# A change to a kernel

A Trainium2 kernel in Tile for eight cores. Each change is traced through the code before it is run; then its result is given, and at the end why.

## The inputs

From the reference program:

~~~python
kernel_name = 'mk_decoder_postln_d1_seqx_r2_952c42'
~~~

The reference program's inputs, by name, type and shape, before any split over the cores:

~~~text
x: bfloat16 [16, 512, 512]
ctx_1024: bfloat16 [16, 512, 512]
L0_attn_Wqkv: bfloat16 [1536, 512]
L0_attn_Wout: bfloat16 [512, 512]
L0_attn_Wgate: bfloat16 [512, 512]
L0_attn_bgate: bfloat16 [512]
L0_attn_decay_param: bfloat16 [16]
L0_ffn_w_gate: bfloat16 [1536, 512]
L0_ffn_w_up: bfloat16 [1536, 512]
L0_ffn_w_down: bfloat16 [512, 1536]
~~~

## The kernel

This version passes the check below.

~~~python
import numpy as np
import ml_dtypes
import concourse.bass as bass
import concourse.tile as tile
from concourse import mybir
from concourse.libnrt import (
    TRN2_NUM_CORES_PER_NODE,
    PhysicalAddress,
    get_dma_mask_from_physical,
    logical_to_physical_core_id,
)
BF = mybir.dt.bfloat16
F32 = mybir.dt.float32
I16 = mybir.dt.int16
U16 = mybir.dt.uint16
ALU = mybir.AluOpType
ACT = mybir.ActivationFunctionType
AX = mybir.AxisListType
NODE = TRN2_NUM_CORES_PER_NODE
PIECES = tuple((i, 1) for i in range(8))
GROUPS = [list(range(8))]
QMAX = 32767.0
def input_shard_spec():
    ax = ("core_a", "core_b", "hbm")
    return {
        "x": (ax, None, None),
        "ctx_1024": (ax, None, None),
        "L0_ffn_w_gate": (ax, None),
        "L0_ffn_w_up": (ax, None),
        "L0_ffn_w_down": (None, ax),
    }
def _plan(node):
    phys = [logical_to_physical_core_id(lg, node, trn_type="TRN2") for lg in range(NODE)]
    return {phys[lg]: (lg % 8, phys[lg - lg % 8]) for lg in range(NODE)}
def _consts():
    ident = np.eye(128, dtype=np.float32)
    p = np.arange(128)
    bones = (p[:, None] // 32 == p[None, :] // 32).astype(np.float32)
    lt = np.zeros((128, 4, 128), np.float32)
    for d in range(4):
        e = p[None, :] + 128 * d - p[:, None]
        lt[:, d, :] = np.where(e >= 0, 0.9 ** np.maximum(e, 0), 0.0)
    return np.concatenate([ident, bones, lt.reshape(128, 512)], axis=1)
def kernel(tc, ins, outs):
    nc = tc.nc
    v, s, g, pe, sy = nc.vector, nc.scalar, nc.gpsimd, nc.tensor, nc.sync
    x, ctx = ins["x"], ins["ctx_1024"]
    wqkv, wout, wgate = ins["L0_attn_Wqkv"], ins["L0_attn_Wout"], ins["L0_attn_Wgate"]
    bgate, decp = ins["L0_attn_bgate"], ins["L0_attn_decay_param"]
    fg, fu, fd = ins["L0_ffn_w_gate"], ins["L0_ffn_w_up"], ins["L0_ffn_w_down"]
    out = outs[0]
    cdram = nc.inline_tensor(_consts().astype(ml_dtypes.bfloat16), name="cbf")
    idf = nc.inline_tensor(np.eye(128, dtype=np.float32), name="cf32")
    wd_dram = nc.dram_tensor("wd_bounce", [192, 512], BF)
    gath = nc.dram_tensor("gath", [1024, 4096], BF)
    from contextlib import ExitStack
    es = ExitStack()
    with es:
        cp = es.enter_context(tc.sbuf_pool(name="const", bufs=1))
        ps_ = tc.psum_pool(name="psum", bufs=1)
        ps = ps_.__enter__()
        def mm_ps(name="mm"):
            return ps.tile([128, 512], F32, name=name, tag="mm", bufs=5)
        def tr_ps(shape, dt=BF):
            return ps.tile(shape, dt, name="trp", tag="tr", bufs=2)
        wp_ = tc.sbuf_pool(name="wts", bufs=1, side="right")
        W = wp_.__enter__()
        cb = cp.tile([128, 768], BF, name="cb")
        idn = cp.tile([128, 128], F32, name="idn")
        ones4 = cp.tile([4, 128], F32, name="ones4")
        mhalf = cp.tile([128, 8], F32, name="mhalf")
        x_tok = cp.tile([128, 8, 512], BF, name="x_tok")
        x2 = cp.tile([128, 8, 512], BF, name="x2")
        xq = W.tile([128, 4, 1024], BF, name="xq")
        eg = W.tile([128, 8, 768], BF, name="eg")
        eu = W.tile([128, 8, 768], BF, name="eu")
        ed = cp.tile([128, 6144], BF, name="ed")
        mg = W.tile([128, 768], BF, name="mg")
        mu = W.tile([128, 768], BF, name="mu")
        ap_ = tc.sbuf_pool(name="attn", bufs=1)
        A = ap_.__enter__()
        wq_nat = A.tile([128, 12, 512], BF, name="wq_nat")
        wg_nat = A.tile([128, 4, 512], BF, name="wg_nat")
        wo_nat = A.tile([128, 4, 512], BF, name="wo_nat")
        gu = A.tile([96, 4, 512], BF, name="gu")
        dn = A.tile([128, 4, 192], BF, name="dn")
        bg4 = A.tile([4, 128], BF, name="bg4")
        dc4 = A.tile([4, 4], BF, name="dc4")
        ct = A.tile([128, 8, 512], BF, name="ct")
        xr = x[:, :, :].flatten().rearrange("(t p f) -> p t f", p=128, f=512)
        wqr = wqkv[:, :].rearrange("(m p) f -> p m f", p=128)
        s.dma_start(out=cb[:], in_=cdram[:, :])
        sy.dma_start(out=x_tok[:, 0:4, :], in_=xr[:, 0:4, :])
        s.dma_start(out=dc4[:], in_=decp[:].rearrange("(m p) -> m p", p=4))
        s.dma_start(out=bg4[:], in_=bgate[:].rearrange("(m p) -> m p", p=128))
        sy.dma_start(out=wq_nat[:, 4:8, :], in_=wqr[:, 4:8, :])
        s.dma_start(out=gu[:, 0:2, :], in_=fg[:, :].rearrange("(t p) f -> p t f", p=96))
        s.dma_start(out=gu[:, 2:4, :], in_=fu[:, :].rearrange("(t p) f -> p t f", p=96))
        sy.dma_start(out=wq_nat[:, 8:12, :], in_=wqr[:, 8:12, :])
        sy.dma_start(out=wq_nat[:, 0:4, :], in_=wqr[:, 0:4, :])
        g.dma_start(out=idn[:], in_=idf[:, :])
        sy.dma_start(out=x_tok[:, 4:8, :], in_=xr[:, 4:8, :])
        sy.dma_start(out=dn[:], in_=fd[:, :].rearrange("(t p) f -> p t f", p=128))
        sy.dma_start(out=wg_nat[:], in_=wgate[:, :].rearrange("(m p) f -> p m f", p=128))
        sy.dma_start(out=wo_nat[:], in_=wout[:, :].rearrange("(m p) f -> p m f", p=128))
        g.dma_start(out=ct[:], in_=ctx[:, :, :].flatten().rearrange("(t p f) -> p t f", p=128, f=512))
        ident, bones, lt = cb[:, 0:128], cb[:, 128:256], cb[:, 256:768]
        s.preload_act_table_set("natural_log_exp_and_others")
        g.memset(ones4[:], 1.0)
        g.memset(mhalf[:], -0.5)
        LN6 = 13.815510557964274
        tiny = A.tile([128, 2], F32, name="tiny")
        g.memset(tiny[:, 0:1], 1e-30)
        g.memset(tiny[:, 1:2], LN6)
        onr = A.tile([1, 512], BF, name="onr")
        g.memset(onr[:], 1.0)
        c2t = ct
        for t in range(8):
            g.tensor_tensor(c2t[:, t, :], ct[:, t, :], ct[:, t, :], ALU.mult)
        xT = [A.tile([128, 4, 512], BF, name=f"xT{b}") for b in range(2)]
        wqT = A.tile([128, 12, 4, 128], BF, name="wqT")
        wgT = A.tile([128, 4, 4, 128], BF, name="wgT")
        woT = A.tile([128, 4, 4, 128], BF, name="woT")
        cols = A.tile([128, 8], F32, name="cols")
        dec = A.tile([128, 4], F32, name="dec")
        outT = [A.tile([128, 4, 512], BF, name=f"outT{b}") for b in range(2)]
        vT = [A.tile([128, 4, 512], BF, name=f"vT{b}") for b in range(2)]
        o2 = vT
        def cpy(eng, dst, src):
            if eng is s:
                s.copy(dst, src)
            else:
                v.tensor_copy(dst, src)
        def transpose_group(dst, srcs, eng):
            w = srcs[0].shape[0]
            pt = tr_ps([128, len(srcs) * w])
            for i, a in enumerate(srcs):
                pe.transpose(pt[:, i * w : (i + 1) * w], a, ident[0 : a.shape[0], 0 : a.shape[0]])
            cpy(eng, dst, pt[:])
        def do_xT(b, c2, eng):
            srcs = [x_tok[:, 4 * b + t, (2 * c2 + c) * 128 : (2 * c2 + c + 1) * 128] for c in range(2) for t in range(4)]
            transpose_group(xT[b][:, 2 * c2 : 2 * c2 + 2, :].rearrange("p a b -> p (a b)"), srcs, eng)
        def do_wT(dst, nat, m2, eng):
            srcs = [nat[:, m, c * 128 : (c + 1) * 128] for m in (2 * m2, 2 * m2 + 1) for c in range(4)]
            transpose_group(dst[:, 2 * m2 : 2 * m2 + 2].rearrange("p a b c -> p (a b c)"), srcs, eng)
        def do_wo(c2, eng):
            srcs = [wo_nat[:, o, (2 * c2 + c) * 128 : (2 * c2 + c + 1) * 128] for c in range(2) for o in range(4)]
            transpose_group(woT[:, 2 * c2 : 2 * c2 + 2].rearrange("p a b c -> p (a b c)"), srcs, eng)
        def do_cols():
            dcb = A.tile([4, 128], BF, name="dcb")
            g.tensor_copy(dcb[:].rearrange("p (a b) -> p a b", b=32), dc4[:].unsqueeze(2).to_broadcast([4, 4, 32]))
            pcol = tr_ps([128, 8])
            pe.transpose(pcol[:, 0:4], bg4[:], ident[0:4, 0:4])
            pe.transpose(pcol[:, 4:8], dcb[:], ident[0:4, 0:4])
            v.tensor_copy(cols[:], pcol[:])
            s.activation(dec[:], cols[:, 4:8], ACT.Exp, scale=-1.0)
            v.tensor_scalar(dec[:], dec[:], 1.0, None, ALU.add)
            v.reciprocal(dec[:], dec[:])
            v.tensor_scalar(dec[:], dec[:], 1e-8, None, ALU.max)
        def quant(src, P, n, dst):
            nb = n // 32
            mx = A.tile([P, nb], F32, name=f"mx{P}", bufs=2)
            rc = A.tile([P, nb], F32, name=f"rc{P}", bufs=2)
            wi = A.tile([P, n], I16, name=f"wi{P}", bufs=2)
            b3 = src.rearrange("p (a b) -> p a b", b=32)
            v.tensor_reduce(mx[:], b3, AX.X, ALU.max, apply_absolute_value=True)
            v.tensor_scalar(mx[:], mx[:], 1.0 / 7.0, 1e-12, ALU.mult, ALU.max)
            v.reciprocal(rc[:], mx[:])
            w3 = wi[:].rearrange("p (a b) -> p a b", b=32)
            v.tensor_tensor(w3, b3, rc[:].unsqueeze(2).to_broadcast([P, nb, 32]), ALU.mult)
            v.tensor_tensor(dst.rearrange("p (a b) -> p a b", b=32), w3, mx[:].unsqueeze(2).to_broadcast([P, nb, 32]), ALU.mult)
        guq = A.tile([96, 4, 512], BF, name="guq")
        dnq = A.tile([128, 768], BF, name="dnq")
        wdT = A.tile([96, 2, 512], BF, name="wdT")
        def do_gu(wsel, mine):
            pt = tr_ps([128, 4, 192])
            for c in range(4):
                for t in range(2):
                    pe.transpose(pt[:, c, t * 96 : (t + 1) * 96], guq[:, 2 * wsel + t, c * 128 : (c + 1) * 128], ident[0:96, 0:96])
            v.tensor_copy(
                mine[:].rearrange("p (i c k) -> p c i k", c=4, k=12),
                pt[:].rearrange("p c (i k) -> p c i k", k=12),
            )
        def do_dn():
            pt = tr_ps([96, 2, 512])
            for t in range(2):
                for h in range(4):
                    pe.transpose(pt[:, t, h * 128 : (h + 1) * 128], dnq[:, h * 192 + t * 96 : h * 192 + (t + 1) * 96], ident)
            v.tensor_copy(wdT[:], pt[:])
            sy.dma_start(out=wd_dram[:, :].rearrange("(t p) f -> p t f", p=96), in_=wdT[:])
        def proj(b, m):
            p_ = mm_ps()
            for c in range(4):
                pe.matmul(p_[:], wqT[:, m, c, :], xT[b][:, c, :], start=(c == 0), stop=(c == 3))
            return p_
        def phi(p_, nm):
            e = A.tile([128, 512], BF, name="e", bufs=3)
            r = A.tile([128, 512], BF, name="r", bufs=3)
            o = A.tile([128, 512], BF, name=nm, bufs=3)
            s.activation(e[:], p_[:], ACT.Exp)
            s.activation(r[:], p_[:], ACT.Relu)
            v.tensor_scalar(e[:], e[:], 1.0, None, ALU.min)
            v.tensor_tensor(o[:], e[:], r[:], ALU.add)
            return o
        def att_a(b, j, mid_pe=None):
            kT = phi(proj(b, 4 + j), "kT")
            pv = proj(b, 8 + j)
            s.copy(vT[b][:, j, :], pv[:])
            if mid_pe:
                mid_pe()
            qT = phi(proj(b, j), "qT")
            kv = A.tile([128, 512], BF, name="kv", bufs=2)
            rkv = A.tile([128, 512], BF, name="rkv", bufs=2)
            rks = A.tile([128, 512], BF, name="rks", bufs=2)
            qk = A.tile([128, 512], BF, name="qk", bufs=2)
            qr = A.tile([128, 512], BF, name="qr", bufs=3)
            db = dec[:, j : j + 1].to_broadcast([128, 512])
            v.tensor_tensor_scan(rks[:], db, kT[:], 0.0, ALU.mult, ALU.add)
            v.tensor_tensor(qk[:], qT[:], rks[:], ALU.mult)
            v.tensor_tensor(kv[:], kT[:], vT[b][:, j, :], ALU.mult)
            v.tensor_tensor_scan(rkv[:], db, kv[:], 0.0, ALU.mult, ALU.add)
            v.tensor_tensor(qr[:], qT[:], rkv[:], ALU.mult)
            return qk, qr
        def att_b(b, j, qk, qr):
            pd = ps.tile([128, 512], F32, name="pd", tag="pd", bufs=1)
            pe.matmul(pd[:], bones, qk[:], start=True, stop=True)
            ld = A.tile([128, 512], F32, name="ld", bufs=2)
            rd = A.tile([128, 512], BF, name="rd", bufs=2)
            s.activation(ld[:], pd[:], ACT.Ln, bias=tiny[:, 0:1])
            s.activation(ld[:], ld[:], ACT.Relu, bias=tiny[:, 1:2])
            s.activation(rd[:], ld[:], ACT.Exp, bias=tiny[:, 1:2], scale=-1.0)
            v.tensor_tensor(outT[b][:, j, :], rd[:], qr[:], ALU.mult)
        def gate(b, m):
            pg = mm_ps()
            for c in range(4):
                pe.matmul(pg[:], wgT[:, m, c, :], outT[b][:, c, :], start=(c == 0), stop=(c == 3))
            gt = A.tile([128, 512], BF, name="gt", bufs=3)
            s.activation(gt[:], pg[:], ACT.Sigmoid, bias=cols[:, m : m + 1])
            d = A.tile([128, 512], BF, name="d", bufs=2)
            v.tensor_tensor(d[:], outT[b][:, m, :], vT[b][:, m, :], ALU.subtract)
            v.tensor_tensor(d[:], d[:], gt[:], ALU.mult)
            v.tensor_tensor(o2[b][:, m, :], d[:], vT[b][:, m, :], ALU.add)
        def q_gu(t):
            quant(gu[:, t, :], 96, 512, guq[:, t, :])
        r1 = wq_nat
        def do_r1(T):
            t = T % 4
            pr = mm_ps()
            for d_ in range(t + 1):
                pe.matmul(pr[:], lt[:, d_ * 128 : (d_ + 1) * 128], c2t[:, T - d_, :], start=(d_ == 0), stop=(d_ == t))
            s.activation(r1[:, T, :], pr[:], ACT.Identity, bias=1.0)
        with tc.manual_schedule(engines={mybir.EngineType.Activation, mybir.EngineType.PE}):
            do_xT(0, 0, v)
            do_xT(0, 1, s)
            do_wT(wqT, wq_nat, 2, v)
            do_wT(wqT, wq_nat, 4, s)
            extra = {
                0: lambda: (do_wT(wqT, wq_nat, 3, v), do_wT(wqT, wq_nat, 5, s), do_wT(wqT, wq_nat, 1, v)),
                1: lambda: (do_xT(1, 0, s), do_xT(1, 1, v)),
                2: lambda: (do_wT(wgT, wg_nat, 0, s), do_r1(0), do_r1(1)),
                3: lambda: (do_wT(wgT, wg_nat, 1, s), do_r1(2), do_r1(3)),
                4: lambda: (do_wo(0, s), do_gu(0, mg), do_r1(4)),
                5: lambda: (do_wo(1, s), do_gu(1, mu), do_r1(5)),
                6: lambda: (do_dn(), do_r1(6), do_r1(7)),
            }
            pend = None
            for n in range(8):
                b, j = n // 4, n % 4
                if n == 0:
                    st_ = att_a(b, j, lambda: (do_cols(), do_wT(wqT, wq_nat, 0, v)))
                else:
                    st_ = att_a(b, j)
                if n < 4:
                    q_gu(n)
                if n == 4:
                    quant(dn[:].rearrange("p a b -> p (a b)"), 128, 768, dnq[:])
                if pend is not None:
                    att_b(*pend)
                if n in extra:
                    extra[n]()
                pend = (b, j) + st_
            gate_order = [(b, m) for b in range(2) for m in range(4)]
            att_b(*pend)
            s.preload_act_table_set("sigmoid_and_others")
            for b, m in gate_order:
                gate(b, m)
        with tc.collective(replica_groups=GROUPS, shared_outs=[eg[:], eu[:], ed[:]], sems=3) as cc:
            cc.remote_dma_broadcast_einops(eg[:], mg[:], remote_sem=cc.sems[0], repeat="R p f -> S p R f")
            cc.remote_dma_broadcast_einops(eu[:], mu[:], remote_sem=cc.sems[1], repeat="R p f -> S p R f")
            cc.remote_dma_broadcast_einops(
                ed[:], wd_dram[:, :].rearrange("(i k) f -> i (k f)", k=12), remote_sem=cc.sems[2], repeat="R i f -> S (R i) f"
            )
            cc.wait_inc(cc.sems[0], 16, acquire=[eg[:]])
            cc.wait_inc(cc.sems[1], 16, acquire=[eu[:]])
            cc.wait_inc(cc.sems[2], 16, acquire=[ed[:]])
        xm = cp.tile([128, 512], I16, name="xm")
        am2 = cp.tile([128, 2], F32, name="am2")
        RS = 512.0 ** -0.5
        for T in range(8):
            b, t = T // 4, T % 4
            py = mm_ps()
            for c in range(4):
                pe.matmul(py[:], o2[b][:, c, t * 128 : (t + 1) * 128], woT[:, c].rearrange("p a b -> p (a b)"), start=(c == 0), stop=False)
            pe.matmul(py[:], ident, x_tok[:, T, :], start=False, stop=True)
            def sm(nm, w=1):
                return A.tile([128, w], F32, name=nm, bufs=4)
            hs, hq, nm, nv, ee, rs, nb = [sm(n_) for n_ in ("hs", "hq", "nm", "nv", "ee", "rs", "nb")]
            junk = A.tile([128, 512], BF, name="junk", bufs=2)
            s.activation(junk[:], py[:], ACT.Copy, accum_out=hs[:])
            s.activation(junk[:], py[:], ACT.Square, scale=RS, accum_out=hq[:])
            v.tensor_scalar(nm[:], hs[:], -1.0 / 512.0, None, ALU.mult)
            v.scalar_tensor_tensor(nv[:], nm[:], nm[:], hq[:], ALU.mult, ALU.subtract)
            v.tensor_scalar(ee[:], nv[:], -1e-5, 1e-10, ALU.mult, ALU.add)
            y = A.tile([128, 512], F32, name="y", bufs=3)
            v.scalar_tensor_tensor(y[:], py[:], nm[:], r1[:, T, :], ALU.add, ALU.mult)
            st2, mv2 = sm("st2", 6), sm("mv2", 2)
            v.bn_stats(st2[:], y[:])
            v.bn_aggr(mv2[:], st2[:])
            v.tensor_tensor(ee[:], ee[:], mv2[:, 1:2], ALU.add)
            g.tensor_tensor(rs[:], ee[:], mhalf[:, 0:1], ALU.pow)
            v.scalar_tensor_tensor(nb[:], mv2[:, 0:1], -1.0, rs[:], ALU.mult, ALU.mult)
            s.activation(x2[:, T, :], y[:], ACT.Identity, bias=nb[:], scale=rs[:])
            if T == 7:
                v.tensor_reduce(am2[:, 0:1], xm[:].bitcast(BF), AX.X, ALU.max)
                v.tensor_reduce(am2[:, 1:2], x2[:, T, :], AX.X, ALU.max, apply_absolute_value=True)
            elif T == 0:
                v.tensor_scalar(xm[:], x2[:, T, :].bitcast(I16), 0x7FFF, None, ALU.bitwise_and)
            else:
                xa = A.tile([128, 512], I16, name="xa", bufs=2)
                v.tensor_scalar(xa[:], x2[:, T, :].bitcast(I16), 0x7FFF, None, ALU.bitwise_and)
                v.tensor_tensor(xm[:].bitcast(BF), xm[:].bitcast(BF), xa[:].bitcast(BF), ALU.max)
            if t % 2 == 1:
                pt = tr_ps([128, 4, 256])
                for c in range(4):
                    for t_ in range(2):
                        pe.transpose(pt[:, c, t_ * 128 : (t_ + 1) * 128], x2[:, T - 1 + t_, c * 128 : (c + 1) * 128], ident)
                cpy(v if T == 7 else s, xq[:, :, (T - 1) * 128 : (T + 1) * 128], pt[:])
        ap_.__exit__(None, None, None)
        ps_.__exit__(None, None, None)
        F = es.enter_context(tc.sbuf_pool(name="ffn", bufs=1))
        G = F.tile([128, 8, 12, 128], BF, name="G")
        U = F.tile([128, 8, 12, 128], BF, name="U")
        ps = es.enter_context(tc.psum_pool(name="psum2", bufs=1))
        def gmax(stat, n, nm):
            pt = ps.tile([n, 128], F32, name="gm", tag="sm", bufs=2)
            pe.transpose(pt[:], stat, idn[:])
            lm = cp.tile([n, 1], F32, name=f"lm{nm}")
            v.tensor_reduce(lm[:], pt[:], AX.X, ALU.max)
            al = cp.tile([n, 8], F32, name=f"al{nm}")
            with tc.collective(replica_groups=GROUPS, shared_outs=[al[:]], sems=1) as cc:
                inc = cc.remote_dma_broadcast_einops(al[:], lm[:], remote_sem=cc.sems[0], repeat="R p f -> S p (R f)")
                cc.wait_inc(cc.sems[0], inc, acquire=[al[:]])
            gm = cp.tile([n, 1], F32, name=f"gq{nm}")
            v.tensor_reduce(gm[:], al[:], AX.X, ALU.max)
            dg = cp.tile([n, n], F32, name=f"dg{nm}")
            v.tensor_scalar(dg[:], idn[0:n, 0:n], gm[:], None, ALU.mult)
            pb = ps.tile([128, n], F32, name="gb", tag="sm", bufs=2)
            pe.matmul(pb[:], ones4[0:n, :], dg[:], start=True, stop=True)
            return pb
        def scl(nm):
            return cp.tile([128, 1], F32, name=nm)
        mx2 = gmax(am2[:], 2, "x")
        sx, rx, t0 = scl("sx"), scl("rx"), scl("t0")
        v.tensor_reduce(t0[:], mx2[:], AX.X, ALU.max)
        v.tensor_scalar(sx[:], t0[:], 1.0 / QMAX, 1e-12, ALU.mult, ALU.max)
        v.reciprocal(rx[:], sx[:])
        fp1_ = tc.sbuf_pool(name="ffn1", bufs=1)
        F1 = fp1_.__enter__()
        for b in range(2):
            for c2 in range(2):
                xi = F1.tile([128, 2, 512], I16, name="xi", tag="sp", bufs=2)
                sl = xq[:, 2 * c2 : 2 * c2 + 2, b * 512 : (b + 1) * 512]
                v.tensor_scalar(xi[:], sl, rx[:], None, ALU.mult)
                v.tensor_copy(sl, xi[:])
        def ffn_mm(w, k):
            p_ = ps.tile([128, 8, 128], F32, name="mm2", tag="mm2", bufs=3)
            for b in range(2):
                for c in range(4):
                    lhs = w[:].rearrange("p R f -> p (R f)")[:, c * 12 + k :: 48]
                    pe.matmul(p_[:, 4 * b : 4 * b + 4].rearrange("p a b -> p (a b)"), lhs, xq[:, c, b * 512 : (b + 1) * 512], start=(c == 0), stop=(c == 3))
            return p_
        R = F1.tile([128, 4, 8, 256], BF, name="R")
        s4 = cp.tile([128, 4], F32, name="s4")
        def rmax(dst, src, src2=None):
            v.tensor_tensor(dst, dst if src2 is None else src2, src, ALU.max)
        def fold(h, widths):
            q = R[:, 2 * h : 2 * h + 2].rearrange("p i a b -> p i (a b)")
            for w in widths:
                v.tensor_tensor(q[:, :, 0:w], q[:, :, 0:w], q[:, :, w : 2 * w], ALU.max)
            if widths[-1] == 128:
                v.tensor_reduce(s4[:, 2 * h : 2 * h + 2], q[:, :, 0:128], AX.X, ALU.max)
        def pair(X, kp):
            return X[:, :, 2 * kp : 2 * kp + 2, :].rearrange("p t k f -> p t (k f)")
        def absmask(dst, src):
            v.tensor_scalar(dst.bitcast(I16), src.bitcast(I16), 0x7FFF, None, ALU.bitwise_and)
        Fs = {}
        def gate_part(kp):
            Ga = R[:, 0] if kp == 0 else F1.tile([128, 8, 256], BF, name="Ga", bufs=2)[:]
            Fa = F1.tile([128, 8, 256], BF, name="Fa", bufs=6)[:]
            for i in range(2):
                p_ = ffn_mm(eg, 2 * kp + i)
                s.copy(G[:, :, 2 * kp + i, :], p_[:])
                if kp == 0:
                    h_ = slice(i * 128, (i + 1) * 128)
                    absmask(Ga[:, :, h_], G[:, :, i, :])
                    s.activation(Fa[:, :, h_], G[:, :, i, :], ACT.Silu, scale=sx[:])
                    absmask(Fa[:, :, h_], Fa[:, :, h_])
            if kp:
                s.activation(Fa, pair(G, kp), ACT.Silu, scale=sx[:])
                absmask(Ga, pair(G, kp))
                rmax(R[:, 0], Ga)
                absmask(Fa, Fa)
            if kp == 1:
                rmax(R[:, 1], Fa, Fs[0])
            elif kp:
                rmax(R[:, 1], Fa)
            Fs[kp] = Fa
        def up_part(kp):
            Fa = Fs[kp]
            if kp < 5:
                Ua = R[:, 2] if kp == 0 else F1.tile([128, 8, 256], BF, name="Ua", tag="Ga", bufs=2)[:]
                for i in range(2):
                    p_ = ffn_mm(eu, 2 * kp + i)
                    s.copy(U[:, :, 2 * kp + i, :], p_[:])
                    if kp < 4:
                        s.activation(Ua[:, :, i * 128 : (i + 1) * 128], p_[:], ACT.Abs)
                if kp >= 4:
                    absmask(Ua, pair(U, kp))
                if kp == 0:
                    v.tensor_tensor(R[:, 3], Fa, Ua, ALU.mult)
                else:
                    Pa = F1.tile([128, 8, 256], BF, name="Pa", tag="sp", bufs=2)
                    v.tensor_tensor(Pa[:], Fa, Ua, ALU.mult)
                    rmax(R[:, 2], Ua)
                    rmax(R[:, 3], Pa[:])
                if kp == 4:
                    fold(1, (1024,))
            else:
                for i in range(2):
                    p_ = ffn_mm(eu, 2 * kp + i)
                    s.copy(U[:, :, 2 * kp + i, :], p_[:])
                    Ua = F1.tile([128, 8, 128], BF, name="Ua1", tag="Ga", bufs=2)
                    absmask(Ua[:], U[:, :, 2 * kp + i, :])
                    Pa = F1.tile([128, 8, 128], BF, name="Pa1", tag="sp", bufs=2)
                    v.tensor_tensor(Pa[:], Fa[:, :, i * 128 : (i + 1) * 128], Ua[:], ALU.mult)
                    q = R[:, 2:4].rearrange("p i a b -> p i (a b)")
                    rmax(q[:, 0, 0:1024], Ua[:].rearrange("p a b -> p (a b)"))
                    rmax(q[:, 1, 0:1024], Pa[:].rearrange("p a b -> p (a b)"))
                fold(1, (512, 256, 128))
        def row(nm, n=2):
            return cp.tile([128, n], F32, name=nm)
        for kp in range(6):
            gate_part(kp)
        fold(0, (1024, 512, 256, 128))
        m2 = gmax(s4[:, 0:2], 2, "g")
        ta, sca, rca = row("ta"), row("sca"), row("rca")
        rg, kf = scl("rg"), scl("kf")
        v.tensor_scalar(ta[:], m2[:], 1.0 / QMAX, None, ALU.mult)
        v.tensor_scalar(ta[:, 0:1], ta[:, 0:1], sx[:], None, ALU.mult)
        v.tensor_scalar(sca[:], ta[:], 1e-12, None, ALU.max)
        v.reciprocal(rca[:], sca[:])
        sgc, sfc = sca[:, 0:1], sca[:, 1:2]
        v.tensor_scalar(rg[:], rca[:, 0:1], sx[:], None, ALU.mult)
        v.tensor_scalar(kf[:], rca[:, 1:2], sgc, 1.0 / 65536.0, ALU.mult, ALU.mult)
        def chain_a(T):
            v.tensor_scalar(G[:, T].bitcast(I16), G[:, T], rg[:], None, ALU.mult)
        Bs = {}
        def chain_b(T):
            S_ = F.tile([128, 12, 128], F32, name="S_", bufs=2)
            B_ = F.tile([128, 12, 128], U16, name="B_", bufs=6)
            s.activation(S_[:], G[:, T].bitcast(I16), ACT.Sigmoid, scale=sgc)
            s.activation(B_[:], S_[:], ACT.Copy, scale=65536.0)
            Bs[T] = B_
        def chain_c(T):
            gi = G[:, T].bitcast(I16)
            v.tensor_tensor(G[:, T], gi, Bs[T][:], ALU.mult)
            v.tensor_scalar(gi, G[:, T], kf[:], None, ALU.mult)
        for kp in range(4):
            up_part(kp)
        for T in range(2):
            chain_a(T)
            chain_b(T)
        up_part(4)
        for T in range(2, 5):
            chain_a(T)
            chain_b(T)
        up_part(5)
        for T in range(5, 6):
            chain_a(T)
            chain_b(T)
        mb = gmax(s4[:, 2:4], 2, "u")
        tb, scb, rcb = row("tb"), row("scb"), row("rcb")
        ru, ko = scl("ru"), scl("ko")
        v.tensor_scalar(tb[:], mb[:], sx[:], 1.0 / QMAX, ALU.mult, ALU.mult)
        v.tensor_scalar(scb[:], tb[:], 1e-12, None, ALU.max)
        v.reciprocal(rcb[:], scb[:])
        rso = rcb[:, 1:2]
        v.tensor_scalar(ru[:], rcb[:, 0:1], sx[:], None, ALU.mult)
        v.tensor_scalar(ko[:], rso, sfc, scb[:, 0:1], ALU.mult, ALU.mult)
        dhi = cp.tile([128, 128], BF, name="dhi")
        dlo = cp.tile([128, 128], BF, name="dlo")
        rhi = cp.tile([128, 1], BF, name="rhi")
        rlo = cp.tile([128, 1], F32, name="rlo")
        ep3 = cp.tile([128, 1], F32, name="ep3")
        def diag():
            v.tensor_copy(rhi[:], rso)
            v.tensor_tensor(rlo[:], rso, rhi[:], ALU.subtract)
            v.tensor_scalar(dhi[:], ident, rso, None, ALU.mult)
            v.tensor_scalar(dlo[:], ident, rlo[:], None, ALU.mult)
            v.tensor_scalar(ep3[:], rso, rso, 1e-5, ALU.mult, ALU.mult)
        for T in range(4):
            chain_c(T)
        for T in range(6, 8):
            chain_a(T)
            chain_b(T)
        fp1_.__exit__(None, None, None)
        wp_.__exit__(None, None, None)
        recv_pool = es.enter_context(tc.sbuf_pool(name="recv", bufs=1, side="right"))
        recv = [recv_pool.tile([128, 7, n_, 512], BF, name=f"recv{i}") for i, (_, n_) in enumerate(PIECES)]
        O = x_tok
        gcc = es.enter_context(tc.collective(replica_groups=GROUPS, shared_outs=[r_[:] for r_ in recv], sems=len(PIECES) + 1))
        plans = [_plan(0), _plan(1)]
        of = out[:, :, :].flatten().rearrange("(r t p f) -> r p t f", r=8, p=128, f=512)
        def gather(i):
            t0, n = PIECES[i]
            sem = gcc.sems[i]
            for arm in tc.SwitchCoreId([mybir.EngineType.Pool, mybir.EngineType.SP], n=2 * NODE):
                plan = plans[arm.node_id_4 & 1]
                me = arm.pa.phys
                rank, root = plan[me]
                if rank:
                    pa = PhysicalAddress.from_phys(root)
                    gcc.remote_dma(
                        recv[i][:, rank - 1, :, :].rearrange("p a b -> p (a b)"),
                        O[:, t0 : t0 + n, :].rearrange("p a b -> p (a b)"),
                        remote_sem=sem,
                        pid=pa.pnc,
                        routing_id=pa.rid,
                        dma_engine_mask=get_dma_mask_from_physical(me, root),
                    )
                else:
                    inc = sum(
                        bin(get_dma_mask_from_physical(p_, root)).count("1")
                        for p_, (r_, root_) in plan.items()
                        if root_ == root and r_
                    )
                    sy.dma_start(out=of[0][:, t0 : t0 + n, :], in_=O[:, t0 : t0 + n, :])
                    gcc.wait_inc(sem, inc, acquire=[recv[i][:]])
                    for t in range(t0, t0 + n):
                        sy.dma_start(
                            out=of[1:8][:, :, t, :].rearrange("r p f -> p r f"),
                            in_=recv[i][:, :, t - t0, :],
                        )
        def down(T, ob):
            p_ = ps.tile([128, 512], F32, name="dn", tag="mm2", bufs=3)
            late = T >= 4
            if not late:
                pe.matmul(p_[:], dhi[:], x2[:, T, :], start=True, stop=False)
                pe.matmul(p_[:], dlo[:], x2[:, T, :], start=False, stop=False)
            for k in range(12):
                pe.matmul(p_[:], ob[:, k, :], ed[:, k * 512 : (k + 1) * 512], start=(late and k == 0), stop=(k == 11))
            if late:
                y = F.tile([128, 512], F32, name="y3", bufs=2)
                v.scalar_tensor_tensor(y[:], p_[:], scb[:, 1:2], x2[:, T, :], ALU.mult, ALU.add)
                p_ = y
            st = F.tile([128, 6], F32, name="st3", bufs=4)
            mv = F.tile([128, 2], F32, name="mv3", bufs=4)
            v.bn_stats(st[:], p_[:])
            v.bn_aggr(mv[:], st[:])
            ee = F.tile([128, 1], F32, name="ee3", bufs=4)
            if late:
                v.tensor_scalar(ee[:], mv[:, 1:2], 1e-5, None, ALU.add)
            else:
                v.tensor_tensor(ee[:], mv[:, 1:2], ep3[:], ALU.add)
            rs = F.tile([128, 1], F32, name="rs3", bufs=4)
            g.tensor_tensor(rs[:], ee[:], mhalf[:, 0:1], ALU.pow)
            nb = F.tile([128, 1], F32, name="nb3", bufs=4)
            v.scalar_tensor_tensor(nb[:], mv[:, 0:1], -1.0, rs[:], ALU.mult, ALU.mult)
            s.activation(O[:, T, :], p_[:], ACT.Identity, bias=nb[:], scale=rs[:])
            for i, (t0, n) in enumerate(PIECES):
                if t0 + n - 1 == T:
                    gather(i)
        def tail(T, ui_eng, oi_eng, ob_eng):
            C_ = U[:, T].bitcast(I16)
            if ui_eng is s:
                s.activation(C_, U[:, T], ACT.Copy, scale=ru[:])
            else:
                v.tensor_scalar(C_, U[:, T], ru[:], None, ALU.mult)
            v.tensor_tensor(U[:, T], G[:, T].bitcast(I16), C_, ALU.mult)
            if oi_eng is s:
                s.activation(C_, U[:, T], ACT.Copy, scale=ko[:])
            else:
                v.tensor_scalar(C_, U[:, T], ko[:], None, ALU.mult)
            cpy(ob_eng, U[:, T], C_)
        for T in range(8):
            tail(T, v if T in (0, 6, 7) else s, v, v if T == 7 else s)
            if T == 0:
                diag()
            if T + 4 < 8:
                chain_c(T + 4)
            down(T, U[:, T])
        done = gcc.remote_sem_update_broadcast(gcc.sems[-1]).ins
        gcc.wait_inc(gcc.sems[-1], done.remote_sem_inc(), acquire=[r_[:] for r_ in recv], block_collective=True)
~~~

## The check

Each version is built for the chip and then run in the instruction-level simulator with its race detector on. The run must end, and the outputs must be finite and agree with the reference within bounds. A version can fail by a data race, a semaphore race, a deadlock, NaN or inf, wrong values, a read of memory that it has not written, or a refusal by the build. The simulator fills memory that was never written with NaN and refuses most reads of bytes that still belong to an earlier tile. Tile gives a tile its slot at its first write; tiles of one tag take their slots in the order in which the code first writes them, while other ready work may be reordered; a deadlock over slots is found when the kernel is built.

## Change 1, to the kernel above

~~~diff
--- before.py
+++ after.py
@@ -341,25 +341,41 @@
         G = F.tile([128, 8, 12, 128], BF, name="G")
         U = F.tile([128, 8, 12, 128], BF, name="U")
         ps = es.enter_context(tc.psum_pool(name="psum2", bufs=1))
-        def gmax(stat, n, nm):
+        def gmax(stat, n, nm, f1=None, f2=None, f3=None):
             pt = ps.tile([n, 128], F32, name="gm", tag="sm", bufs=2)
             pe.transpose(pt[:], stat, idn[:])
             lm = cp.tile([n, 1], F32, name=f"lm{nm}")
+            if f1:
+                f1()
             v.tensor_reduce(lm[:], pt[:], AX.X, ALU.max)
             al = cp.tile([n, 8], F32, name=f"al{nm}")
             with tc.collective(replica_groups=GROUPS, shared_outs=[al[:]], sems=1) as cc:
                 inc = cc.remote_dma_broadcast_einops(al[:], lm[:], remote_sem=cc.sems[0], repeat="R p f -> S p (R f)")
                 cc.wait_inc(cc.sems[0], inc, acquire=[al[:]])
+            if f2:
+                f2()
             gm = cp.tile([n, 1], F32, name=f"gq{nm}")
             v.tensor_reduce(gm[:], al[:], AX.X, ALU.max)
             dg = cp.tile([n, n], F32, name=f"dg{nm}")
             v.tensor_scalar(dg[:], idn[0:n, 0:n], gm[:], None, ALU.mult)
             pb = ps.tile([128, n], F32, name="gb", tag="sm", bufs=2)
             pe.matmul(pb[:], ones4[0:n, :], dg[:], start=True, stop=True)
+            if f3:
+                f3()
             return pb
+        wrm = cp.tile([128, 2], F32, name="wrm")
+        def warm_pe(dep, n):
+            wps = ps.tile([128, 512], F32, name="wps", tag="sm", bufs=2)
+            for _ in range(n):
+                pe.matmul(wps[:], ident, dep, start=True, stop=True)
+        def warm_act(func, dep):
+            s.activation(wrm[:, 0:1], dep, func)
         def scl(nm):
             return cp.tile([128, 1], F32, name=nm)
         mx2 = gmax(am2[:], 2, "x")
+        g.memset(wrm[:], 0.0)
+        warm_act(ACT.Silu, am2[:, 0:1])
+        warm_pe(x2[:, 7, :], 24)
         sx, rx, t0 = scl("sx"), scl("rx"), scl("t0")
         v.tensor_reduce(t0[:], mx2[:], AX.X, ALU.max)
         v.tensor_scalar(sx[:], t0[:], 1.0 / QMAX, 1e-12, ALU.mult, ALU.max)
@@ -368,7 +384,7 @@
         F1 = fp1_.__enter__()
         for b in range(2):
             for c2 in range(2):
-                xi = F1.tile([128, 2, 512], I16, name="xi", tag="sp", bufs=2)
+                xi = F1.tile([128, 2, 512], I16, name="xi", tag="UP", bufs=2)
                 sl = xq[:, 2 * c2 : 2 * c2 + 2, b * 512 : (b + 1) * 512]
                 v.tensor_scalar(xi[:], sl, rx[:], None, ALU.mult)
                 v.tensor_copy(sl, xi[:])
@@ -395,7 +411,7 @@
             v.tensor_scalar(dst.bitcast(I16), src.bitcast(I16), 0x7FFF, None, ALU.bitwise_and)
         Fs = {}
         def gate_part(kp):
-            Ga = R[:, 0] if kp == 0 else F1.tile([128, 8, 256], BF, name="Ga", bufs=2)[:]
+            Ga = R[:, 0] if kp == 0 else F1.tile([128, 8, 256], BF, name="Ga", tag="UP", bufs=2)[:]
             Fa = F1.tile([128, 8, 256], BF, name="Fa", bufs=6)[:]
             for i in range(2):
                 p_ = ffn_mm(eg, 2 * kp + i)
@@ -415,53 +431,27 @@
             elif kp:
                 rmax(R[:, 1], Fa)
             Fs[kp] = Fa
-        def up_part(kp):
-            Fa = Fs[kp]
-            if kp < 5:
-                Ua = R[:, 2] if kp == 0 else F1.tile([128, 8, 256], BF, name="Ua", tag="Ga", bufs=2)[:]
-                for i in range(2):
-                    p_ = ffn_mm(eu, 2 * kp + i)
-                    s.copy(U[:, :, 2 * kp + i, :], p_[:])
-                    if kp < 4:
-                        s.activation(Ua[:, :, i * 128 : (i + 1) * 128], p_[:], ACT.Abs)
-                if kp >= 4:
-                    absmask(Ua, pair(U, kp))
-                if kp == 0:
-                    v.tensor_tensor(R[:, 3], Fa, Ua, ALU.mult)
-                else:
-                    Pa = F1.tile([128, 8, 256], BF, name="Pa", tag="sp", bufs=2)
-                    v.tensor_tensor(Pa[:], Fa, Ua, ALU.mult)
-                    rmax(R[:, 2], Ua)
-                    rmax(R[:, 3], Pa[:])
-                if kp == 4:
-                    fold(1, (1024,))
-            else:
-                for i in range(2):
-                    p_ = ffn_mm(eu, 2 * kp + i)
-                    s.copy(U[:, :, 2 * kp + i, :], p_[:])
-                    Ua = F1.tile([128, 8, 128], BF, name="Ua1", tag="Ga", bufs=2)
-                    absmask(Ua[:], U[:, :, 2 * kp + i, :])
-                    Pa = F1.tile([128, 8, 128], BF, name="Pa1", tag="sp", bufs=2)
-                    v.tensor_tensor(Pa[:], Fa[:, :, i * 128 : (i + 1) * 128], Ua[:], ALU.mult)
-                    q = R[:, 2:4].rearrange("p i a b -> p i (a b)")
-                    rmax(q[:, 0, 0:1024], Ua[:].rearrange("p a b -> p (a b)"))
-                    rmax(q[:, 1, 0:1024], Pa[:].rearrange("p a b -> p (a b)"))
-                fold(1, (512, 256, 128))
+        UP = {}
+        def up_mm(kp, act_abs):
+            UP_ = R[:, 2:4] if kp == 0 else F1.tile([128, 2, 8, 256], BF, name="UP", tag="UP", bufs=2)[:]
+            UP[kp] = UP_
+            for i in range(2):
+                p_ = ffn_mm(eu, 2 * kp + i)
+                s.copy(U[:, :, 2 * kp + i, :], p_[:])
+                if act_abs:
+                    s.activation(UP_[:, 0, :, i * 128 : (i + 1) * 128], p_[:], ACT.Abs)
+            if not act_abs:
+                absmask(UP_[:, 0], pair(U, kp))
+        def up_p(kp):
+            v.tensor_tensor(UP[kp][:, 1], Fs[kp], UP[kp][:, 0], ALU.mult)
+        def up_r(kp):
+            if kp:
+                rmax(R[:, 2:4], UP[kp])
         def row(nm, n=2):
             return cp.tile([128, n], F32, name=nm)
-        for kp in range(6):
-            gate_part(kp)
-        fold(0, (1024, 512, 256, 128))
-        m2 = gmax(s4[:, 0:2], 2, "g")
         ta, sca, rca = row("ta"), row("sca"), row("rca")
         rg, kf = scl("rg"), scl("kf")
-        v.tensor_scalar(ta[:], m2[:], 1.0 / QMAX, None, ALU.mult)
-        v.tensor_scalar(ta[:, 0:1], ta[:, 0:1], sx[:], None, ALU.mult)
-        v.tensor_scalar(sca[:], ta[:], 1e-12, None, ALU.max)
-        v.reciprocal(rca[:], sca[:])
         sgc, sfc = sca[:, 0:1], sca[:, 1:2]
-        v.tensor_scalar(rg[:], rca[:, 0:1], sx[:], None, ALU.mult)
-        v.tensor_scalar(kf[:], rca[:, 1:2], sgc, 1.0 / 65536.0, ALU.mult, ALU.mult)
         def chain_a(T):
             v.tensor_scalar(G[:, T].bitcast(I16), G[:, T], rg[:], None, ALU.mult)
         Bs = {}
@@ -475,28 +465,9 @@
             gi = G[:, T].bitcast(I16)
             v.tensor_tensor(G[:, T], gi, Bs[T][:], ALU.mult)
             v.tensor_scalar(gi, G[:, T], kf[:], None, ALU.mult)
-        for kp in range(4):
-            up_part(kp)
-        for T in range(2):
-            chain_a(T)
-            chain_b(T)
-        up_part(4)
-        for T in range(2, 5):
-            chain_a(T)
-            chain_b(T)
-        up_part(5)
-        for T in range(5, 6):
-            chain_a(T)
-            chain_b(T)
-        mb = gmax(s4[:, 2:4], 2, "u")
         tb, scb, rcb = row("tb"), row("scb"), row("rcb")
         ru, ko = scl("ru"), scl("ko")
-        v.tensor_scalar(tb[:], mb[:], sx[:], 1.0 / QMAX, ALU.mult, ALU.mult)
-        v.tensor_scalar(scb[:], tb[:], 1e-12, None, ALU.max)
-        v.reciprocal(rcb[:], scb[:])
         rso = rcb[:, 1:2]
-        v.tensor_scalar(ru[:], rcb[:, 0:1], sx[:], None, ALU.mult)
-        v.tensor_scalar(ko[:], rso, sfc, scb[:, 0:1], ALU.mult, ALU.mult)
         dhi = cp.tile([128, 128], BF, name="dhi")
         dlo = cp.tile([128, 128], BF, name="dlo")
         rhi = cp.tile([128, 1], BF, name="rhi")
@@ -508,11 +479,60 @@
             v.tensor_scalar(dhi[:], ident, rso, None, ALU.mult)
             v.tensor_scalar(dlo[:], ident, rlo[:], None, ALU.mult)
             v.tensor_scalar(ep3[:], rso, rso, 1e-5, ALU.mult, ALU.mult)
-        for T in range(4):
-            chain_c(T)
-        for T in range(6, 8):
-            chain_a(T)
-            chain_b(T)
+        msch = es.enter_context(tc.manual_schedule(engines={mybir.EngineType.Activation, mybir.EngineType.DVE}))
+        for kp in range(6):
+            gate_part(kp)
+        warm_act(ACT.Sigmoid, wrm[:, 1:2])
+        up_mm(0, True)
+        up_p(0)
+        fold(0, (1024, 512, 256, 128))
+        up_mm(1, True)
+        up_mm(2, True)
+        up_mm(3, True)
+        def g1():
+            up_p(1)
+            up_r(1)
+        def g2():
+            up_p(2)
+            up_r(2)
+        m2 = gmax(s4[:, 0:2], 2, "g", g1, g2, lambda: up_p(3))
+        v.tensor_scalar(ta[:], m2[:], 1.0 / QMAX, None, ALU.mult)
+        v.tensor_scalar(ta[:, 0:1], ta[:, 0:1], sx[:], None, ALU.mult)
+        v.tensor_scalar(sca[:], ta[:], 1e-12, None, ALU.max)
+        v.reciprocal(rca[:], sca[:])
+        up_r(3)
+        v.tensor_scalar(rg[:], rca[:, 0:1], sx[:], None, ALU.mult)
+        v.tensor_scalar(kf[:], rca[:, 1:2], sgc, 1.0 / 65536.0, ALU.mult, ALU.mult)
+        up_mm(4, True)
+        chain_a(0)
+        chain_a(1)
+        up_p(4)
+        up_r(4)
+        up_mm(5, False)
+        chain_a(2)
+        up_p(5)
+        up_r(5)
+        chain_b(0)
+        chain_b(1)
+        chain_b(2)
+        fold(1, (1024, 512, 256, 128))
+        def u1():
+            chain_a(3)
+            chain_a(4)
+            chain_c(0)
+            chain_b(3)
+            chain_b(4)
+        def u2():
+            chain_a(5)
+            chain_b(5)
+            chain_c(1)
+        mb = gmax(s4[:, 2:4], 2, "u", u1, u2, lambda: chain_c(2))
+        v.tensor_scalar(tb[:], mb[:], sx[:], 1.0 / QMAX, ALU.mult, ALU.mult)
+        v.tensor_scalar(scb[:], tb[:], 1e-12, None, ALU.max)
+        v.reciprocal(rcb[:], scb[:])
+        v.tensor_scalar(ru[:], rcb[:, 0:1], sx[:], None, ALU.mult)
+        v.tensor_scalar(ko[:], rso, sfc, scb[:, 0:1], ALU.mult, ALU.mult)
+        warm_pe(G[:, 0:1, 0:4, :].rearrange("p t k f -> p (t k f)"), 14)
         fp1_.__exit__(None, None, None)
         wp_.__exit__(None, None, None)
         recv_pool = es.enter_context(tc.sbuf_pool(name="recv", bufs=1, side="right"))
@@ -551,15 +571,21 @@
                             out=of[1:8][:, :, t, :].rearrange("r p f -> p r f"),
                             in_=recv[i][:, :, t - t0, :],
                         )
-        def down(T, ob):
+        DN = {}
+        LATE = (0, 4, 5, 6, 7)
+        def down(T):
+            ob = U[:, T]
             p_ = ps.tile([128, 512], F32, name="dn", tag="mm2", bufs=3)
-            late = T >= 4
+            late = T in LATE
             if not late:
                 pe.matmul(p_[:], dhi[:], x2[:, T, :], start=True, stop=False)
                 pe.matmul(p_[:], dlo[:], x2[:, T, :], start=False, stop=False)
             for k in range(12):
                 pe.matmul(p_[:], ob[:, k, :], ed[:, k * 512 : (k + 1) * 512], start=(late and k == 0), stop=(k == 11))
-            if late:
+            DN[T] = p_
+        def ln_a(T):
+            p_ = DN[T]
+            if T in LATE:
                 y = F.tile([128, 512], F32, name="y3", bufs=2)
                 v.scalar_tensor_tensor(y[:], p_[:], scb[:, 1:2], x2[:, T, :], ALU.mult, ALU.add)
                 p_ = y
@@ -568,36 +594,74 @@
             v.bn_stats(st[:], p_[:])
             v.bn_aggr(mv[:], st[:])
             ee = F.tile([128, 1], F32, name="ee3", bufs=4)
-            if late:
+            if T in LATE:
                 v.tensor_scalar(ee[:], mv[:, 1:2], 1e-5, None, ALU.add)
             else:
                 v.tensor_tensor(ee[:], mv[:, 1:2], ep3[:], ALU.add)
             rs = F.tile([128, 1], F32, name="rs3", bufs=4)
             g.tensor_tensor(rs[:], ee[:], mhalf[:, 0:1], ALU.pow)
+            DN[T] = (p_, mv, rs)
+        def ln_b(T):
+            p_, mv, rs = DN[T]
             nb = F.tile([128, 1], F32, name="nb3", bufs=4)
             v.scalar_tensor_tensor(nb[:], mv[:, 0:1], -1.0, rs[:], ALU.mult, ALU.mult)
             s.activation(O[:, T, :], p_[:], ACT.Identity, bias=nb[:], scale=rs[:])
             for i, (t0, n) in enumerate(PIECES):
                 if t0 + n - 1 == T:
                     gather(i)
-        def tail(T, ui_eng, oi_eng, ob_eng):
+        def ui(T, eng):
             C_ = U[:, T].bitcast(I16)
-            if ui_eng is s:
+            if eng is s:
                 s.activation(C_, U[:, T], ACT.Copy, scale=ru[:])
             else:
                 v.tensor_scalar(C_, U[:, T], ru[:], None, ALU.mult)
+        def tail(T, ob_eng):
+            C_ = U[:, T].bitcast(I16)
             v.tensor_tensor(U[:, T], G[:, T].bitcast(I16), C_, ALU.mult)
-            if oi_eng is s:
-                s.activation(C_, U[:, T], ACT.Copy, scale=ko[:])
-            else:
-                v.tensor_scalar(C_, U[:, T], ko[:], None, ALU.mult)
+            v.tensor_scalar(C_, U[:, T], ko[:], None, ALU.mult)
             cpy(ob_eng, U[:, T], C_)
-        for T in range(8):
-            tail(T, v if T in (0, 6, 7) else s, v, v if T == 7 else s)
-            if T == 0:
-                diag()
-            if T + 4 < 8:
-                chain_c(T + 4)
-            down(T, U[:, T])
+            down(T)
+        ui(0, v)
+        ui(1, s)
+        tail(0, v)
+        diag()
+        chain_a(6)
+        tail(1, s)
+        chain_b(6)
+        ui(2, v)
+        tail(2, s)
+        chain_c(3)
+        chain_a(7)
+        ui(3, s)
+        ln_a(0)
+        tail(3, s)
+        ln_b(0)
+        chain_b(7)
+        chain_c(4)
+        ln_a(1)
+        ui(4, v)
+        tail(4, s)
+        ln_b(1)
+        chain_c(5)
+        ui(5, s)
+        ln_a(2)
+        tail(5, s)
+        ln_b(2)
+        ui(6, v)
+        chain_c(6)
+        ln_a(3)
+        tail(6, s)
+        ln_b(3)
+        chain_c(7)
+        ui(7, v)
+        tail(7, v)
+        ln_a(4)
+        ln_b(4)
+        ln_a(5)
+        ln_b(5)
+        ln_a(6)
+        ln_b(6)
+        ln_a(7)
+        ln_b(7)
         done = gcc.remote_sem_update_broadcast(gcc.sems[-1]).ins
         gcc.wait_inc(gcc.sems[-1], done.remote_sem_inc(), acquire=[r_[:] for r_ in recv], block_collective=True)
~~~

### Trace

1. The diff, in order.
- `gmax` gains hooks f1 to f3.
- New `wrm`, `warm_pe`, `warm_act`; `wps` takes PSUM tag "sm". Calls: Silu warm-up, and 24 matmuls on `x2[:, 7, :]`.
- `xi` and `Ga` move to SBUF tag "UP", bufs=2.
- `up_part` becomes `up_mm`/`up_p`/`up_r`, with a joint [128,2,8,256] tile.
- The FFN sequence is rewritten under a manual schedule of Activation and DVE, then a 14-matmul warm-up on `G`.
- `down` splits into `down`, `ln_a`, `ln_b`; T=0 joins the late set; `ui` leaves `tail`; the loop is unrolled with staggering.

2. SBUF. Before, "sp" was 2 × 4096 and "Ga" 2 × 4096, 16384 bytes. Now "UP" is 2 × 8192 = 16384. `wrm` adds 32 bytes, its 8 padded to a slot. Growth is negligible.

3. PSUM. "mm2" holds 3 tiles of 4096 bytes, six banks; "sm" holds two. `wps` is 2048 bytes, one bank, so eight in all. First `wps`: pt of gmax x is freed by the `lm` reduce, leaving a slot while pb waits for `t0`. Later pairs need pb's reader, an earlier `lm` reduce or the last `wps` write, none of which waits on them. Each matmul has start=True and fills 512 columns, so banks are legal.

4. Does the third "UP" tile of the up phase lock? UP[1] and UP[2] take the slots of Ga(4) and Ga(5), freed by `rmax(R[:, 0], Ga)` on DVE. UP[3]'s first write is the Abs on Activation and waits for `up_r(1)`. That is in `g1`, on DVE after `fold(0)` and before the `lm` reduce; beyond earlier DVE work it needs only Abs outputs of `up_mm(1)`, earlier on Activation. UP[4] waits for `up_r(2)` in `g2`, which DVE reaches before the `gm` reduce. UP[5] is first written by `absmask` on DVE after `up_r(3)` on the same queue. No cycle.

5. Values of the up part. kp=0 uses `R[:, 2:4]`: Abs into index 0, product into index 1, all written before any rmax. For kp 1 to 5, `rmax(R[:, 2:4], UP[kp])` has free dims 2, 8, 256 and covers both. The rmax for kp 1 to 5 all precede `fold(1, (1024, 512, 256, 128))`, whose first width halves 2048. `Fa` has six slots for six live tiles. The result matches the old maxima.

6. `B_` has six slots. b0 to b5 fill them; b6 waits for `chain_c(0)` in `u1`, b7 for `chain_c(1)` in `u2`, both earlier in DVE order. `S_` is written and read on Activation only. For each T, a, b, c, then `tail` come in order; for T=7, `chain_a(7)` precedes `chain_b(7)`, `chain_c(7)`, then `tail(7)`.

7. Down. T=0 is late, so it needs no `dhi`; `diag()` precedes `tail(1)`, whose `down(1)` reads `dhi` and `dlo`, and precedes `ln_a(1)`, which reads `ep3`. Three "dn" slots: `down(3)` needs p0, freed in `ln_a(0)` by the `y` write. `down(4)` needs p1, freed by the Activation of `ln_b(1)`, traced after `tail(4)`. Could that lock? Only PE waits; Activation finishes the `tail(4)` copy and goes on to `ln_b(1)`, which needs only `ln_a(1)` and DVE's `nb`. `down(7)` waits for `ln_a(4)`, independent of it. `y3` with two slots is freed by each `ln_b`. For late T the scale `scb[:, 1:2]` and added x2 match epsilon 1e-5.

8. Warm-up inputs. `warm_act(ACT.Silu, am2[:, 0:1])` reads a tile reduced at T=7 and writes `wrm[:, 0:1]`, ordered after the memset. `warm_act(ACT.Sigmoid, wrm[:, 1:2])` reads zeros from that memset. `warm_pe(x2[:, 7, :], 24)` reads finite bf16 written at T=7. These are clean.

9. What does the second warm-up read? `warm_pe(G[:, 0:1, 0:4, :].rearrange("p t k f -> p (t k f)"), 14)` is traced after gmax u, and `u1` held `chain_c(0)`. Its last line is `v.tensor_scalar(gi, G[:, T], kf[:], None, ALU.mult)` with `gi = G[:, T].bitcast(I16)`. Tile orders the matmul after that write, and nothing later writes `G[:, 0]`. So PE reads int16 codes under the BF dtype of `G`: 128 × 512 of them.

10. Are those codes finite as bf16? Exponent bits all ones means 0x7F80 to 0x7FFF, codes 32640 to 32767, and 0xFF80 to 0xFFFF, codes -128 to -1. Code -1 is 0xFFFF, a NaN; -128 is 0xFF80, minus infinity. The codes are Silu values scaled to ±32767, so slightly negative gate values land in -128 to -1. Among 65536 elements of a roughly symmetric gate, hundreds are expected.

11. Does another line use int16 codes as BF? `tail` reads `G[:, T].bitcast(I16)`, and `chain_b` and `chain_c` read with the bitcast too. `xm[:].bitcast(BF)` holds masked bf16 values, which are finite. So this is the only such read. With `ident` stationary, the contraction runs over 128 partitions and 0 × NaN is NaN, so a column with one such code becomes NaN in `wps` on all partitions.

12. Does it reach an output? `wps` has no reader, and the next users of its bank would overwrite with start=True. The Trainium skill's PSUM page says `first_mm` overwrites data, so nothing leaks into `O`. The outputs stay finite. What remains is whether the check faults a NaN on the way; it names NaN or inf as a failure, and fills unwritten memory with NaN.

13. Weighing. Slots, queues, shapes and values close. The one certain fact is a matmul consuming and producing NaN or inf in a scratch bank, on every schedule. A check of instruction results would stop there; a check of outputs alone would pass. The forecast leans to NaN on the way, with moderate confidence.

Verdict before the run: it produces NaN or inf (chance of passing: 42 in 100).

### Result

The version produced NaN or inf.

~~~text
concourse.bass_interp.WorkerFailure: Worker process crashed during simulation: 2 (exit code 1), 3 (exit code 1), 4 (exit code 1), 7 (exit code 1), 8 (exit code 1)
Worker 2 raised bass_rust.NonfiniteError: G_1213 has 4229 nan elements, 6.45294189453125%
(The other workers' errors are in this exception's `raised`, and on stderr.)
~~~

## Trying a fix

Steps 9 to 11 found it: `G_1213` is the operand of the 14-matmul `warm_pe`, and its 4229 nan elements are 6.4529% of the 128 × 512 codes read as bfloat16. The warm-up needs finite bfloat16 of the same shape; `x2[:, 7, :]` already serves the first one.

~~~diff
--- before.py
+++ after.py
@@ -533,5 +533,5 @@
         v.tensor_scalar(ru[:], rcb[:, 0:1], sx[:], None, ALU.mult)
         v.tensor_scalar(ko[:], rso, sfc, scb[:, 0:1], ALU.mult, ALU.mult)
-        warm_pe(G[:, 0:1, 0:4, :].rearrange("p t k f -> p (t k f)"), 14)
+        warm_pe(x2[:, 7, :], 14)
         fp1_.__exit__(None, None, None)
         wp_.__exit__(None, None, None)
~~~

`x2[:, 7, :]` is finite, has 512 columns, lives in `cp` and is never rewritten after T=7, so no new wait on a later writer arises. The second `wps` still follows `pb` of gmax u in tag "sm", so its place after that matmul survives. No space is added. The remaining risk is a fault in the staggered tail that the stop at the warm-up hid; its slots and orders close on recount. Chance of passing: 88 in 100.

The patched version passed the check.

The run confirms that the finite operand removes the stop and that the staggered tail, which the stop had hidden, passes; the patched version was not run on a chip. The patch cures the nonfinite read and adds no order. It keeps all 14 matmuls, and `wps` still follows `pb`, whose `gm` reduce comes after `chain_c(0)` in DVE order, so the warm-up keeps its place.

## Why change 1 failed

The simulator stops on a nonfinite matmul operand, whether or not anything uses the result; the rule comes from the message. Before the change no matmul read `G`, and every read of its int16 codes went through a bitcast to I16.

`wps` has no reader, so no NaN could reach `O`. On a chip, too, nothing would read that scratch bank and the outputs would be unchanged: only the checker objects.

The trace in hindsight. Steps 9 and 10 decided it: int16 codes left in `G[:, 0]` and read as BF.

Three statements are false. Step 11, "becomes NaN in `wps` on all partitions": that holds for a NaN code, but a column whose only such code is an infinity (-128 or 32640) keeps that infinity on its own partition and becomes NaN on the other 127. Step 10, "hundreds are expected": worker 2 reports thousands. Step 12, "the next users of its bank would overwrite with start=True": the second warm-up follows `gmax` "u", the last user of tag "sm", so no later tile takes that bank; the missing reader alone keeps the NaN out of the outputs.

The result settles the doubt left in steps 12 and 13: the check faults a nonfinite matmul operand on the way. The rest of the change, traced in steps 2 to 8, stands in the patched version, which passed.

To carry over. When a dummy matmul is added to keep PE busy, check what its operand's bytes hold at that point under the dtype of the view through which the matmul reads them, above all where a tile has been rewritten through a bitcast to int16.
